# A change to a kernel

A Trainium2 kernel in raw Bass. Each change is traced through the code before it is run; then its result is given, and at the end why.

## The inputs

From the reference program:

~~~python
kernel_name = 'mk_adj_preln_d1_adj_r2_1bc152'
_drawn_inputs = setup_inputs
def setup_inputs(seed: int=0):
    np.random.seed(seed)
    _w = jnp.asarray
    def _rec_inputs():
        import jax
        import jax.numpy as jnp
        _gk = jax.random.key(seed)
        x = -0.0002928 + 1 * jax.random.normal(jax.random.fold_in(_gk, 1), (4096, 256), jnp.float32)
        _w = (1.0 + jnp.arange(4096, dtype=jnp.float32)) ** (-0.5)
        _w = _w / _w.mean()
        _pij = jnp.clip(0.00195312 * _w[:, None] * _w[None, :], 0.0, 1.0)
        _a = jax.random.uniform(jax.random.fold_in(_gk, 2), (4096, 4096)) < _pij
        _a = jnp.logical_or(_a, jnp.swapaxes(_a, -1, -2))
        _a = jnp.logical_or(_a, jnp.eye(4096, dtype=bool))
        _af = _a.astype(jnp.float32)
        _af = _af * jax.random.uniform(jax.random.fold_in(_gk, 3), (4096, 4096), jnp.float32, 0.05, 5.41998)
        adj = _af
        return (x, adj)
    x, adj = _rec_inputs()
    def _L0_gnn_setup():
        import jax, jax.numpy as jnp
        import numpy as np
        N = 4096
        D = 256
        key = jax.random.key(seed)
        ks = jax.random.split(key, 6)
        s = 1.0 / np.sqrt(D)
        return {'x': jax.random.normal(ks[0], (N, D), jnp.float32), 'spatial_encoding': jax.random.normal(ks[1], (N, N), jnp.float32), 'edge_encoding': jax.random.normal(ks[2], (N, N), jnp.float32), 'Wq': jax.random.normal(ks[3], (D, D), jnp.float32) * s, 'bq': jnp.zeros((D,), jnp.float32), 'Wk': jax.random.normal(ks[4], (D, D), jnp.float32) * s, 'bk': jnp.zeros((D,), jnp.float32), 'Wv': jax.random.normal(ks[5], (D, D), jnp.float32) * s, 'bv': jnp.zeros((D,), jnp.float32)}
    _L0_gnn_all = _L0_gnn_setup()
    _L0_gnn_in = {k: v for k, v in _L0_gnn_all.items() if k in ('Wq', 'bq', 'Wk', 'bk', 'Wv', 'bv')}
    del _L0_gnn_all
    return {'x': x, 'adj': adj, 'L0_gnn_Wq': _L0_gnn_in['Wq'], 'L0_gnn_bq': _L0_gnn_in['bq'], 'L0_gnn_Wk': _L0_gnn_in['Wk'], 'L0_gnn_bk': _L0_gnn_in['bk'], 'L0_gnn_Wv': _L0_gnn_in['Wv'], 'L0_gnn_bv': _L0_gnn_in['bv']}
def setup_inputs(seed=0):
    import zlib
    import numpy as np
    out = dict(_drawn_inputs(seed))
    spreads = {'L0_gnn_bq': (0.0, 0.71), 'L0_gnn_bk': (0.0, 0.8), 'L0_gnn_bv': (0.0, 0.1)}
    factors = {}
    for name, (base, spread) in spreads.items():
        noise = np.random.default_rng([zlib.crc32(name.encode()), seed]).standard_normal(out[name].shape)
        drawn = base * np.exp(spread * noise) if base else spread * noise
        out[name] = jnp.asarray(drawn.astype(out[name].dtype))
    for name, factor in factors.items():
        out[name] = (out[name] * factor).astype(out[name].dtype)
    return out
~~~

## The kernel

This version passes the check below. Lines that stand in the diff are not repeated here, as marked.

~~~python
import concourse.bass as bass
from concourse import mybir
from contextlib import ExitStack
def graph_attention_kernel(nc, x_groups, adj_units, w_pack, b_pack, bv, out):
    f32 = mybir.dt.float32
    f32r = mybir.dt.float32r
    ALU = mybir.AluOpType
    ACT = mybir.ActivationFunctionType
    AX = mybir.AxisListType
    P = 128
    D = 256
    DB = D // P
    GROUPS, _, GT, _ = x_groups.shape
    TILES = GROUPS * GT
    BLOCKS, UNITS = adj_units.shape[0], adj_units.shape[1]
    QB = adj_units.shape[4]
    QS = QB // P
# ... lines 18 to 24 stand in the diff
    EPS = 1e-5
    QSCALE = 0.5 * float(D) ** -0.5
    WB = 2 * DB * D + DB * D
    VW = D + 2
    ctx = ExitStack()
    with ctx:
        def sb(name, shape, dt=f32, within=ctx):
            return within.enter_context(nc.sbuf_tensor(name, shape, dt))
        def sem(name):
            return ctx.enter_context(nc.semaphore(name))
        hT = sb("hT", [P, 2, DB, TILES * P], f32r)
        v = sb("v", [P, TILES, D + VW], f32r)
        qhl = sb("qhl", [P, 2, 2, DB, QB], f32r)
        G = sb("G", [P, 2, DB, D], f32r)
        ident = sb("ident", [P, P])
        bv_rows = sb("bv_rows", [P, D])
        acc = sb("acc", [P, BANK])
        row_max = sb("row_max", [P, QS])
        row_shift = sb("row_shift", [P, QS])
        max_rows = sb("max_rows", [P, QS, P])
        m_row = sb("m_row", [P, 2, QB])
        row_terms = sb("row_terms", [P, TILES])
        query_bias = sb("query_bias", [P, DB])
        term_bias = sb("term_bias", [P, 1])
        inv_sum = sb("inv_sum", [P, QS])
        ring_a = sb("ring_a", [P, FIRST, BANK])
# ... lines 51 to 65 stand in the diff
        p_hi = sb("p_hi", [P, PB, KT, QB], f32r)
        p_lo = sb("p_lo", [P, PB, KT, QB], f32r)
        x_res = sb("x_res", [P, QS, D])
        ps = ctx.enter_context(nc.psum_tensor("ps", [P, 8, BANK], f32))
        S_BANK, E_BANK, O_BANK, A_BANK, X_BANK = 0, 2, 4, 6, 7
        HT_BANK, V_BANKS = 2, (4, 6)
        wqk_nat = w_all[:, 0:2 * DB * D].rearrange("p (w o i) -> p w o i", w=2, o=DB)
        wv_nat = w_all[:, 2 * DB * D:WB].rearrange("p (i o) -> p i o", i=DB)
        bq_col = bias_cols[:, 0:DB]
        bk_pair = bias_cols[:, DB:3 * DB].rearrange("p (k n) -> p k n", k=DB)
        def slot(s):
            n = s % RING
# ... lines 78 to 91 stand in the diff
        s_zero = sem("ident_zeroed")
        s_ident = sem("ident_made")
        s_const = sem("constants_made")
        s_nhi = sem("wq_wk_hi_written")
        s_nlo = sem("wq_wk_lo_written")
        s_whi = sem("wv_hi_written")
        s_wlo = sem("wv_lo_written")
        s_bb = sem("bias_products_ready")
        s_g = sem("G_done")
        s_ghi = sem("G_hi_written")
        s_glo = sem("G_lo_written")
        s_bmm = sem("bias_terms_done")
        s_uhi = sem("wq_bk_hi_written")
        s_ulo = sem("wq_bk_lo_written")
        s_stat = sem("bn_stats_done")
# ... lines 107 to 113 stand in the diff
        s_vmm = sem("v_projected")
        s_vhi = sem("v_hi_written")
        s_vlo = sem("v_lo_written")
        s_qmm = sem("q_projected")
        s_qhi = sem("q_hi_written")
        s_qlo = sem("q_lo_written")
# ... lines 120 to 125 stand in the diff
        s_rows = sem("row_max_spread")
        s_bcast = sem("row_max_broadcast")
        s_m = sem("row_max_in_rows")
        s_sub = sem("max_subtracted")
        s_exp = sem("exp_written")
        s_phi = sem("p_hi_written")
        s_plo = sem("p_lo_written")
        s_pv = sem("pv_done")
        s_inv = sem("inv_sum_ready")
        s_xb = sem("x_res_biased")
        s_fin = sem("result_ready")
        block = ctx.enter_context(nc.Block())
        @block.sync
        def _(sp):
            def load_adj(s):
                if s >= RING:
                    sp.wait_ge(s_exp, s - RING + 1)
# ... lines 143 to 151 stand in the diff
                sp.dma_start(x_res[:, :, :], x_groups[b * QS // GT, :, b * QS % GT:b * QS % GT + QS])\
                    .then_inc(s_xr, 16)
# ... lines 154 to 166 stand in the diff
                load_adj(s)
            for g in range(2, GROUPS):
                load_x(g)
                load_adj(2 * g - 2)
# ... lines 171 to 180 stand in the diff
                    load_adj(s)
                b, u = (s - RING) // UNITS, (s - RING) % UNITS
                if b >= 1 and u == 2:
                    store(b - 1)
                if u == 4:
                    if b == 0:
                        sp.wait_ge(s_vmm, TILES // 2)
                    load_x_res(b)
            store(BLOCKS - 1)
            sp.wait_ge(s_out, 16 * BLOCKS)
        @block.gpsimd
        def _(pool):
            nc.gpsimd.memset(ident[:, :], 0.0).then_inc(s_zero, 1)
            pool.wait_ge(s_zero, 1)
            nc.gpsimd.affine_select(out=ident[:, :], in_=ident[:, :], compare_op=ALU.not_equal, fill=1.0,
                                    base=0, pattern=[[-1, P]], channel_multiplier=1).then_inc(s_ident, 1)
            nc.gpsimd.memset(minus_half[:, :], -0.5)
            nc.gpsimd.memset(ones[:, :], 1.0)
            nc.gpsimd.memset(v[:, :, D:VW].bitcast(f32), 1.0).then_inc(s_const, 1)
# ... lines 200 to 220 stand in the diff
                if u == 0:
                    pool.wait_ge(s_m, b + 1)
                m = m_row[:, b % 2].rearrange("p (one q) -> p one q", one=1).broadcast_to([P, KT, QB])
                nc.gpsimd.tensor_tensor(slot_tiles(w), slot_tiles(w), m, ALU.subtract).then_inc(s_sub, 1)
                if u == UNITS - 4:
                    pool.wait_ge(s_xr, 16 * (b + 1))
                    at = bv_rows[:, :].rearrange("p (one d) -> p one d", one=1).broadcast_to([P, QS, D])
                    nc.gpsimd.tensor_tensor(x_res[:, :, :], x_res[:, :, :], at, ALU.add).then_inc(s_xb, 1)
# ... lines 229 to 242 stand in the diff
                for ib in range(DB):
                    for a, c in ((0, 0), (0, 1), (1, 0)):
                        last = nc.tensor.matmul(dst, lhs(a, ib), rhs(c, ib), start=(n == 0), stop=(n == 3 * DB - 1))
                        n += 1
                return last
            def multiply_weights():
                pe.wait_ge(s_nlo, 2)
                for m in range(DB):
                    last = split_product(ps[:, V_BANKS[1], m * D:(m + 1) * D],
                                         lambda a, ob: wqk[:, 0, a, ob, m * P:(m + 1) * P],
                                         lambda a, ob: wqk[:, 1, a, ob, :])
                last.then_inc(s_g, 1)
                pe.wait_ge(s_bb, 1)
                for m in range(DB):
                    for ob in range(DB):
                        nc.tensor.matmul(ps[:, V_BANKS[0], 2 * m:2 * m + 2], wqk_nat[:, 0, ob, m * P:(m + 1) * P],
                                         bk_pair[:, ob, :], start=(ob == 0), stop=(ob == DB - 1))
                for m in range(DB):
                    for ob in range(DB):
                        nc.tensor.matmul(ps[:, V_BANKS[0], 2 * DB + m:2 * DB + m + 1],
                                         wqk_nat[:, 1, ob, m * P:(m + 1) * P],
                                         bq_col[:, ob:ob + 1], start=(ob == 0), stop=(ob == DB - 1))
                for ob in range(DB):
                    last = nc.tensor.matmul(ps[:, V_BANKS[0], 3 * DB:3 * DB + 1], ones[:, :],
                                            bias_products[:, ob:ob + 1], start=(ob == 0), stop=(ob == DB - 1))
                last.then_inc(s_bmm, 1)
            def project_q(b):
                if b == 1:
                    pe.wait_ge(s_qlo, 1)
                if b >= 2:
                    pe.wait_ge(s_red, b - 1)
                for ob in range(DB):
                    last = split_product(ps[:, X_BANK, ob * QB:(ob + 1) * QB],
                                         lambda a, ib: G[:, a, ib, ob * P:(ob + 1) * P],
                                         lambda a, ib: hT[:, a, ib, b * QB:(b + 1) * QB])
# ... lines 278 to 284 stand in the diff
                                         lambda a, ib: hT[:, a, ib, t * P:(t + 1) * P],
                                         lambda c, ib: wv_T[:, c, ib, :])
                last.then_inc(s_vmm, 1)
            def scores(s):
                b, u = s // UNITS, s % UNITS
                if u == 0:
                    pe.wait_ge(s_qlo, b + 1)
                if s >= 2:
                    pe.wait_ge(s_add, s - 1)
                for k in range(KT):
                    at = (KT * u + k) * P
                    last = split_product(ps[:, S_BANK + s % 2, k * QB:(k + 1) * QB],
                                         lambda a, ib: hT[:, a, ib, at:at + P],
# ... lines 298 to 310 stand in the diff
                for i in range(QS):
                    last = nc.tensor.transpose(ps[:, X_BANK, i * P:(i + 1) * P], max_rows[:, i, :], ident[:, :])
                last.then_inc(s_bcast, 1)
            def weigh_values(w):
                b, u = w // UNITS, w % UNITS
                if u == 0 and b > 0:
                    pe.wait_ge(s_fin, b)
                pe.wait_ge(s_plo, w + 1)
                for k in range(KT):
                    n = KT * u + k
                    for i in range(QS):
                        hi = p_hi[:, w % PB, k, i * P:(i + 1) * P]
                        lo = p_lo[:, w % PB, k, i * P:(i + 1) * P]
                        nc.tensor.matmul(ps[:, O_BANK + i, 0:VW], hi, v[:, n, 0:VW], start=(n == 0), stop=False)
                        nc.tensor.matmul(ps[:, O_BANK + i, 0:D], hi, v[:, n, VW:VW + D], start=False, stop=False)
                        last = nc.tensor.matmul(ps[:, O_BANK + i, 0:VW], lo, v[:, n, 0:VW], start=False,
                                                stop=(n == TILES - 1))
                last.then_inc(s_pv, 1)
# ... lines 329 to 351 stand in the diff
                if u == 0 and b <= BLOCKS:
                    turn_max(b - 1)
                if u == 1 and b <= BLOCKS:
# ... lines 355 to 372 stand in the diff
                    act.wait_ge(s_score, UNITS * (b - 1))
                for ob in range(DB):
                    nc.scalar.activation(qhl[:, b % 2, 0, ob, :], ps[:, X_BANK, ob * QB:(ob + 1) * QB], ACT.Identity,
# ... lines 376 to 383 stand in the diff
            act.wait_ge(s_wv, 16)
# ... lines 385 to 390 stand in the diff
            nc.scalar.mul(term_bias[:, :], ps[:, V_BANKS[0], 3 * DB:3 * DB + 1], QSCALE).then_inc(s_uhi, 1)
# ... lines 392 to 402 stand in the diff
                if w >= 2:
                    act.wait_ge(s_plo, w - 1)
                nc.scalar.activation(ps[:, E_BANK + w % 2, :], slot(w), ACT.Exp, scale=2.0).then_inc(s_exp, 1)
            def write_p_hi(w):
                act.wait_ge(s_exp, w + 1)
                if w >= PB:
                    act.wait_ge(s_pv, w - PB + 1)
                nc.scalar.copy(p_hi[:, w % PB], bank_tiles(E_BANK + w % 2)).then_inc(s_phi, 1)
# ... lines 411 to 445 stand in the diff
                    last = nc.vector.scalar_tensor_tensor(qhl[:, b % 2, 1, ob, :],
                                                          ps[:, X_BANK, ob * QB:(ob + 1) * QB],
# ... lines 448 to 458 stand in the diff
                nc.vector.tensor_tensor(slot(s), ps[:, S_BANK + s % 2, :], slot(s), ALU.add).then_inc(s_add, 1)
            def running_max(s):
                b, u = s // UNITS, s % UNITS
# ... lines 462 to 478 stand in the diff
                nc.vector.tensor_tensor(row_shift[:, :], row_max[:, :], term, ALU.add).then_inc(s_shift, 1)
                dve.wait_ge(s_shift, b + 1)
                wide = [a.rearrange("p (i one) -> p i one", one=1).broadcast_to([P, QS, P])
                        for a in (row_shift[:, :], term)]
                nc.vector.tensor_tensor(max_rows[:, :, :], wide[0], wide[1], ALU.subtract).then_inc(s_rows, 1)
            def write_p_lo(w):
                dve.wait_ge(s_phi, w + 1)
                nc.vector.tensor_tensor(p_lo[:, w % PB], bank_tiles(E_BANK + w % 2), p_hi[:, w % PB].bitcast(f32),
                                        ALU.subtract).then_inc(s_plo, 1)
            def finish(b):
                dve.wait_ge(s_pv, UNITS * (b + 1))
                nc.vector.reciprocal(inv_sum[:, :], ps[:, O_BANK:O_BANK + QS, D]).then_inc(s_inv, 1)
                dve.wait_ge(s_inv, b + 1)
                dve.wait_ge(s_xb, b + 1)
                for i in range(QS):
# ... lines 494 to 548 stand in the diff
                    q_lo(b + 1)
def kernel(**inputs):
    import numpy as np
    import concourse.bacc as bacc
    from concourse.bass_utils import run_bass_kernel_spmd
    P, QB, KT, GT = 128, 256, 2, 4
    x = np.asarray(inputs["x"])
    adj = np.asarray(inputs["adj"])
    n, d = x.shape
    wq, wk, wv = (np.asarray(inputs[f"L0_gnn_W{c}"]) for c in "qkv")
    bq, bk, bv = (np.asarray(inputs[f"L0_gnn_b{c}"]) for c in "qkv")
    def halves(a):
        return a.reshape(d // P, P, -1).transpose(1, 0, 2).reshape(P, -1)
    pad = np.zeros((P, d // P, 2), np.float32)
    pad[:, :, 0] = bk.reshape(d // P, P).T
    arrays = {
        "in_x": np.ascontiguousarray(x.reshape(-1, GT, P, d).transpose(0, 2, 1, 3)),
        "in_adj": np.ascontiguousarray(
            adj.reshape(n // QB, QB, n // (KT * P), KT, P).transpose(0, 2, 4, 3, 1)),
        "in_w": np.ascontiguousarray(np.concatenate(
            [halves(wq), halves(wk), halves(wv.T)], axis=1)),
        "in_b": np.ascontiguousarray(np.concatenate([bq.reshape(d // P, P).T, pad.reshape(P, -1)], axis=1)),
        "in_bv": np.ascontiguousarray(bv),
    }
    nc = bacc.Bacc("TRN2", target_bir_lowering=False, num_devices=1)
    args = [nc.dram_tensor(k, a.shape, mybir.dt.from_np(a.dtype), kind="ExternalInput").ap()
            for k, a in arrays.items()]
    out = nc.dram_tensor("out", [n // QB, P, QB // P, d], mybir.dt.float32, kind="ExternalOutput").ap()
    graph_attention_kernel(nc, *args, out)
    result = run_bass_kernel_spmd(nc, [arrays], core_ids=[0])
    return result.results[0]["out"].transpose(0, 2, 1, 3).reshape(n, d)
~~~

## The check

Each version is built for the chip and then run in the instruction-level simulator with its race detector on. The run must end, and the outputs must be finite and agree with the reference within bounds. A version can fail by a data race, a semaphore race, a deadlock, NaN or inf, wrong values, a read of memory that it has not written, or a refusal by the build. The simulator fills memory that was never written with NaN and refuses most reads of bytes that still belong to an earlier tile.

## Change 1, to the kernel above

~~~diff
--- before.py
+++ after.py
@@ -18,7 +18,10 @@
     KT = adj_units.shape[3]
     BANK = KT * QB
     STEPS = BLOCKS * UNITS
-    LAG = UNITS + 4
+    LAG = UNITS + 6
+    HOLD = (STEPS - 5,)
+    WARM = 14
+    XB = 3
     RING = 23
     PB = 3
     FIRST = UNITS
@@ -51,15 +54,21 @@
         with ExitStack() as early:
             wqk = sb("wqk", [P, 2, 2, DB, D], f32r, early)
             w_all = sb("w_all", [P, WB], f32, early)
+        with ExitStack() as later:
+            x_third = sb("x_third", [P, GT, D], f32, later)
+            sb("between", [P, 3, BANK], f32, later)
+            v_full = sb("v_full", [P, 2, 2, D], f32, later)
         ring_b = sb("ring_b", [P, RING - FIRST, BANK])
         with ExitStack() as prelude:
-            x_rows = sb("x_rows", [P, 2, GT, D], f32, prelude)
+            x_pair = sb("x_pair", [P, 2, GT, D], f32, prelude)
             wv_T = sb("wv_T", [P, 2, DB, VW], f32r, prelude)
             stats = sb("stats", [P, GT, 6], f32, prelude)
-            mean_var = sb("mean_var", [P, 2, GT, 2], f32, prelude)
+            mean_var = sb("mean_var", [P, XB, GT, 2], f32, prelude)
             var_eps = sb("var_eps", [P, GT], f32, prelude)
+            minus_mean = sb("minus_mean", [P, GT], f32, prelude)
             minus_half = sb("minus_half", [P, GT], f32, prelude)
-            rstd = sb("rstd", [P, 2, GT], f32, prelude)
+            rstd = sb("rstd", [P, XB, GT], f32, prelude)
+            offset = sb("offset", [P, XB, GT], f32, prelude)
             bias_cols = sb("bias_cols", [P, 3 * DB], f32, prelude)
             ones = sb("ones", [P, P], f32, prelude)
             bias_products = sb("bias_products", [P, DB], f32, prelude)
@@ -78,14 +87,18 @@
             return ring_a[:, n, :] if n < FIRST else ring_b[:, n - FIRST, :]
         def slot_tiles(s):
             return slot(s).rearrange("p (k q) -> p k q", k=KT)
+        def rows(g):
+            return x_third[:, :, :] if g % XB == 2 else x_pair[:, g % XB]
+        def due(s):
+            return None if s in HOLD else s - LAG - sum(h < s for h in HOLD)
         def bank_tiles(n):
             return ps[:, n, :].rearrange("p (k q) -> p k q", k=KT)
-        s_wqk = sem("wq_wk_loaded")
+        s_w = [sem(f"w{c}_loaded") for c in "qk"]
         s_wv = sem("wv_biases_loaded")
         s_bv = sem("bv_loaded")
         s_bc = sem("bias_columns_loaded")
         s_x0 = [sem(f"x_tile_loaded{j}") for j in range(GT)]
-        s_x = [sem(f"x_rows_loaded{b}") for b in range(2)]
+        s_x = [sem(f"x_rows_loaded{b}") for b in range(XB)]
         s_adj = [sem(f"adj_loaded{n}") for n in range(RING)]
         s_xr = sem("x_res_loaded")
         s_out = sem("out_stored")
@@ -107,7 +120,10 @@
         s_mv = sem("mean_var_ready")
         s_ve = sem("var_eps_ready")
         s_rstd = sem("rstd_ready")
+        s_off = sem("offset_ready")
         s_norm = sem("x_normalized")
+        s_norm2 = sem("x_tiles_2_3_normalized")
+        s_vfull = sem("v_copied")
         s_ht = sem("h_transposed")
         s_hhi = sem("h_hi_written")
         s_hlo = sem("h_lo_written")
@@ -120,6 +136,7 @@
         s_score = sem("scores_done")
         s_add = sem("logits_written")
         s_acc = sem("running_max_written")
+        s_cols = sem("key_halves_joined")
         s_turn = sem("max_turned")
         s_red = sem("row_max_reduced")
         s_shift = sem("row_max_shifted")
@@ -143,9 +160,11 @@
                 sp.dma_start(slot(s), adj_units[s // UNITS, s % UNITS].rearrange("p k q -> p (k q)"))\
                     .then_inc(s_adj[s % RING], 16)
             def load_x(g):
-                if g >= 2:
-                    sp.wait_ge(s_ht, DB * (g - 2) + DB)
-                sp.dma_start(x_rows[:, g % 2], x_groups[g]).then_inc(s_x[g % 2], 16)
+                if g == 2:
+                    sp.wait_ge(s_g, 1)
+                if g >= XB:
+                    sp.wait_ge(s_ht, DB * (g - XB + 1))
+                sp.dma_start(rows(g), x_groups[g]).then_inc(s_x[g % XB], 16)
             def load_x_res(b):
                 if b > 0:
                     sp.wait_ge(s_out, 16 * b)
@@ -154,13 +173,9 @@
             def store(b):
                 sp.wait_ge(s_fin, b + 1)
                 sp.dma_start(out[b], x_res[:, :, :]).then_inc(s_out, 16)
-            for j in range(2):
-                sp.dma_start(x_rows[:, 0, j], x_groups[0, :, j]).then_inc(s_x0[j], 16)
-            sp.dma_start(w_all[:, 0:2 * DB * D], w_pack[:, 0:2 * DB * D]).then_inc(s_wqk, 16)
-            for j in range(2, GT):
-                sp.dma_start(x_rows[:, 0, j], x_groups[0, :, j]).then_inc(s_x0[j], 16)
+            for j in range(GT):
+                sp.dma_start(rows(0)[:, j], x_groups[0, :, j]).then_inc(s_x0[j], 16)
             sp.dma_start(w_all[:, 2 * DB * D:], w_pack[:, 2 * DB * D:WB]).then_inc(s_wv, 16)
-            sp.dma_start(bias_cols[:, :], b_pack).then_inc(s_bc, 16)
             load_x(1)
             sp.dma_start(bv_rows[:, :], bass.AP(bv.tensor, 0, [[0, P], [1, D]])).then_inc(s_bv, 16)
             for s in range(2):
@@ -171,10 +186,13 @@
                 load_adj(2 * g - 1)
             for s in range(2 * GROUPS - 2, FIRST):
                 load_adj(s)
-            sp.wait_ge(s_ulo, 1)
             sp.wait_ge(s_glo, 1)
             sp.wait_ge(s_bmm, 1)
-            for s in range(FIRST, RING):
+            sp.wait_ge(s_ht, DB * (GROUPS - 2))
+            for s in range(FIRST, RING - 2):
+                load_adj(s)
+            sp.wait_ge(s_vlo, 2 * GROUPS)
+            for s in range(RING - 2, RING):
                 load_adj(s)
             for s in range(RING, STEPS + UNITS):
                 if s < STEPS:
@@ -200,21 +218,28 @@
             pool.wait_ge(s_const, 1)
             def make_rstd(g):
                 pool.wait_ge(s_mv, g + 1)
-                nc.gpsimd.tensor_scalar(var_eps[:, :], mean_var[:, g % 2, :, 1], EPS, 1.0, ALU.add, ALU.mult)\
+                nc.gpsimd.tensor_scalar(var_eps[:, :], mean_var[:, g % XB, :, 1], EPS, 1.0, ALU.add, ALU.mult)\
                     .then_inc(s_ve, 1)
-                pool.wait_ge(s_ve, g + 1)
-                nc.gpsimd.tensor_tensor(rstd[:, g % 2], var_eps[:, :], minus_half[:, :], ALU.pow).then_inc(s_rstd, 1)
-            def normalize(g):
+                nc.gpsimd.tensor_scalar(minus_mean[:, :], mean_var[:, g % XB, :, 0], -1.0, 0.0, ALU.mult, ALU.add)\
+                    .then_inc(s_ve, 1)
+                pool.wait_ge(s_ve, 2 * g + 2)
+                nc.gpsimd.tensor_tensor(rstd[:, g % XB], var_eps[:, :], minus_half[:, :], ALU.pow).then_inc(s_rstd, 1)
                 pool.wait_ge(s_rstd, g + 1)
-                for j in range(GT):
-                    last = nc.gpsimd.tensor_scalar(x_rows[:, g % 2, j], x_rows[:, g % 2, j],
-                                                   mean_var[:, g % 2, j, 0:1], rstd[:, g % 2, j:j + 1],
-                                                   ALU.subtract, ALU.mult)
-                last.then_inc(s_norm, 1)
+                nc.gpsimd.tensor_tensor(offset[:, g % XB], minus_mean[:, :], rstd[:, g % XB], ALU.mult)\
+                    .then_inc(s_off, 1)
+            def v_lo(g, pair):
+                pool.wait_ge(s_vhi, 2 * g + pair + 1)
+                t = GT * g + 2 * pair
+                nc.gpsimd.tensor_tensor(v[:, t:t + 2, VW:VW + D], v_full[:, pair], v[:, t:t + 2, 0:D].bitcast(f32),
+                                        ALU.subtract).then_inc(s_vlo, 1)
             make_rstd(0)
-            for g in range(1, GROUPS):
-                make_rstd(g)
-                normalize(g)
+            make_rstd(1)
+            make_rstd(2)
+            for g in range(GROUPS):
+                v_lo(g, 0)
+                v_lo(g, 1)
+                if g + XB < GROUPS:
+                    make_rstd(g + XB)
             pool.wait_ge(s_bv, 16)
             for w in range(STEPS):
                 b, u = w // UNITS, w % UNITS
@@ -229,14 +254,18 @@
         @block.tensor
         def _(pe):
             pe.wait_ge(s_ident, 1)
+            for _ in range(WARM):
+                nc.tensor.transpose(ps[:, X_BANK, 0:P], ident[:, :], ident[:, :])
             def transpose_h(g):
                 pe.wait_ge(s_norm, g + 1)
+                if g == 0:
+                    pe.wait_ge(s_norm2, 1)
                 for ib in range(DB):
                     if g > 0:
-                        pe.wait_ge(s_hlo, DB * (g - 1) + ib + 1)
+                        pe.wait_ge(s_hlo, g)
                     for j in range(GT):
                         last = nc.tensor.transpose(ps[:, HT_BANK + ib, j * P:(j + 1) * P],
-                                                   x_rows[:, g % 2, j, ib * P:(ib + 1) * P], ident[:, :])
+                                                   rows(g)[:, j, ib * P:(ib + 1) * P], ident[:, :])
                     last.then_inc(s_ht, 1)
             def split_product(dst, lhs, rhs):
                 n = 0
@@ -278,7 +307,7 @@
                 last.then_inc(s_qmm, 1)
             def project_v(g, pair):
                 if g > 0:
-                    pe.wait_ge(s_vlo, 2 * (g - 1) + pair + 1)
+                    pe.wait_ge(s_vhi, 2 * (g - 1) + pair + 1)
                 for n in range(2):
                     t = GT * g + 2 * pair + n
                     last = split_product(ps[:, V_BANKS[pair] + n, 0:VW],
@@ -298,13 +327,12 @@
                                          lambda c, ib: qhl[:, b % 2, c, ib, :])
                 last.then_inc(s_score, 1)
             def turn_max(b):
-                pe.wait_ge(s_acc, b + 1)
+                pe.wait_ge(s_cols, b + 1)
                 if b + 1 < BLOCKS:
                     pe.wait_ge(s_qlo, b + 2)
                 for i in range(QS):
-                    for k in range(KT):
-                        last = nc.tensor.transpose(ps[:, X_BANK, (i * KT + k) * P:(i * KT + k + 1) * P],
-                                                   acc[:, k * QB + i * P:k * QB + (i + 1) * P], ident[:, :])
+                    last = nc.tensor.transpose(ps[:, X_BANK, i * P:(i + 1) * P], max_rows[:, i, :],
+                                               ident[:, :])
                 last.then_inc(s_turn, 1)
             def spread_max(b):
                 pe.wait_ge(s_rows, b + 1)
@@ -329,23 +357,26 @@
             multiply_weights()
             transpose_h(0)
             pe.wait_ge(s_glo, 1)
-            pe.wait_ge(s_hlo, DB)
+            pe.wait_ge(s_hlo, 1)
             project_q(0)
+            pe.wait_ge(s_ulo, 1)
+            project_v(0, 0)
             project_q(1)
-            pe.wait_ge(s_ulo, 1)
-            for g in range(GROUPS):
+            transpose_h(1)
+            scores(0)
+            pe.wait_ge(s_qlo, 2)
+            project_v(0, 1)
+            scores(1)
+            for g in range(1, GROUPS):
                 if g + 1 < GROUPS:
                     transpose_h(g + 1)
-                if g > 0:
-                    pe.wait_ge(s_hlo, DB * g + DB)
+                pe.wait_ge(s_hlo, g + 1)
                 project_v(g, 0)
                 scores(2 * g)
-                if g == 0:
-                    pe.wait_ge(s_qlo, 2)
                 project_v(g, 1)
                 scores(2 * g + 1)
             pe.wait_ge(s_vlo, 2 * GROUPS)
-            for s in range(FIRST, STEPS + LAG):
+            for s in range(FIRST, STEPS + LAG + len(HOLD)):
                 b, u = s // UNITS, s % UNITS
                 if s < STEPS:
                     scores(s)
@@ -355,18 +386,33 @@
                     spread_max(b - 1)
                 if u == UNITS // 2 and b + 1 < BLOCKS:
                     project_q(b + 1)
-                if s >= LAG:
-                    weigh_values(s - LAG)
+                if s not in HOLD and due(s) >= 0:
+                    weigh_values(due(s))
         @block.scalar
         def _(act):
-            act.wait_ge(s_wqk, 16)
             for w in range(2):
+                nc.scalar.dma_start(w_all[:, w * DB * D:(w + 1) * DB * D], w_pack[:, w * DB * D:(w + 1) * DB * D])\
+                    .then_inc(s_w[w], 16)
+            nc.scalar.dma_start(bias_cols[:, :], b_pack).then_inc(s_bc, 16)
+            for w in range(2):
+                act.wait_ge(s_w[w], 16)
                 nc.scalar.copy(wqk[:, w, 0], wqk_nat[:, w]).then_inc(s_nhi, 1)
             def h_hi(g):
-                for ib in range(DB):
-                    act.wait_ge(s_ht, DB * g + ib + 1)
-                    nc.scalar.activation(hT[:, 0, ib, g * GT * P:(g + 1) * GT * P], ps[:, HT_BANK + ib, :],
-                                         ACT.Relu).then_inc(s_hhi, 1)
+                if g == 0:
+                    for ib in range(DB):
+                        act.wait_ge(s_ht, ib + 1)
+                        last = nc.scalar.activation(hT[:, 0, ib, 0:GT * P], ps[:, HT_BANK + ib, :], ACT.Relu)
+                else:
+                    act.wait_ge(s_ht, DB * g + DB)
+                    last = nc.scalar.activation(hT[:, 0, :, g * GT * P:(g + 1) * GT * P],
+                                                ps[:, HT_BANK:HT_BANK + DB, :], ACT.Relu)
+                last.then_inc(s_hhi, 1)
+            def normalize(g, tiles):
+                act.wait_ge(s_off, g + 1)
+                for j in tiles:
+                    last = nc.scalar.activation(rows(g)[:, j], rows(g)[:, j], ACT.Identity,
+                                                bias=offset[:, g % XB, j:j + 1], scale=rstd[:, g % XB, j:j + 1])
+                return last
             def q_hi(b):
                 act.wait_ge(s_qmm, b + 1)
                 if b >= 2:
@@ -376,8 +422,11 @@
                                          bias=query_bias[:, ob:ob + 1]).then_inc(s_qhi, 1)
             def v_hi(g, pair):
                 act.wait_ge(s_vmm, 2 * g + pair + 1)
+                if g > 0:
+                    act.wait_ge(s_vlo, 2 * (g - 1) + pair + 1)
                 t = GT * g + 2 * pair
                 at = ps[:, V_BANKS[pair]:V_BANKS[pair] + 2, :]
+                nc.scalar.copy(v_full[:, pair], at[:, :, 0:D])
                 nc.scalar.copy(v[:, t:t + 2, 0:D], at[:, :, 0:D])
                 nc.scalar.activation(row_terms[:, t:t + 2], at[:, :, D], ACT.Identity, bias=term_bias[:, :],
                                      scale=QSCALE).then_inc(s_vhi, 1)
@@ -385,6 +434,7 @@
             nc.scalar.copy(wv_T[:, 0, :, 0:D], wv_nat).then_inc(s_whi, 1)
             act.wait_ge(s_g, 1)
             nc.scalar.mul(G[:, 0], ps[:, V_BANKS[1], :].rearrange("p (i o) -> p i o", i=DB), QSCALE).then_inc(s_ghi, 1)
+            normalize(0, range(GT // 2, GT)).then_inc(s_norm2, 1)
             act.wait_ge(s_bmm, 1)
             nc.scalar.copy(wv_T[:, 0, :, D:VW], ps[:, V_BANKS[0], 0:2 * DB].rearrange("p (i n) -> p i n", n=2))
             nc.scalar.mul(query_bias[:, :], ps[:, V_BANKS[0], 2 * DB:3 * DB], QSCALE)
@@ -392,11 +442,18 @@
             h_hi(0)
             act.wait_ge(s_uhi, 1)
             q_hi(0)
+            act.wait_ge(s_wlo, 1)
+            v_hi(0, 0)
             q_hi(1)
-            for g in range(GROUPS):
+            h_hi(1)
+            v_hi(0, 1)
+            normalize(2, range(GT)).then_inc(s_norm, 1)
+            for g in range(1, GROUPS):
                 if g + 1 < GROUPS:
                     h_hi(g + 1)
                 v_hi(g, 0)
+                if g + 2 < GROUPS:
+                    normalize(g + 2, range(GT)).then_inc(s_norm, 1)
                 v_hi(g, 1)
             def exponential(w):
                 act.wait_ge(s_sub, w + 1)
@@ -411,35 +468,40 @@
             def keep_max(b):
                 act.wait_ge(s_bcast, b + 1)
                 nc.scalar.copy(m_row[:, b % 2], ps[:, X_BANK, 0:QB]).then_inc(s_m, 1)
-            for s in range(FIRST, STEPS + LAG):
+            for s in range(FIRST, STEPS + LAG + len(HOLD)):
                 b, u = s // UNITS, s % UNITS
-                if LAG - 1 <= s < STEPS + LAG - 1:
-                    write_p_hi(s - LAG + 1)
+                if s not in HOLD and 0 <= due(s) + 1 < STEPS:
+                    write_p_hi(due(s) + 1)
                 if u == 1 and b <= BLOCKS:
                     keep_max(b - 1)
-                if LAG - 2 <= s < STEPS + LAG - 2:
-                    exponential(s - LAG + 2)
+                if s not in HOLD and 0 <= due(s) + 2 < STEPS:
+                    exponential(due(s) + 2)
                 if u == UNITS // 2 and b + 1 < BLOCKS:
                     q_hi(b + 1)
         @block.vector
         def _(dve):
+            def tile_stats(g, j):
+                if g == 0:
+                    dve.wait_ge(s_x0[j], 16)
+                elif j == 0:
+                    dve.wait_ge(s_x[g % XB], 16 * (g // XB + (1 if g % XB else 0)))
+                nc.vector.bn_stats(stats[:, j], rows(g)[:, j]).then_inc(s_stat, 1)
             def group_stats(g):
-                for j in range(GT):
-                    if g == 0:
-                        dve.wait_ge(s_x0[j], 16)
-                    elif j == 0:
-                        dve.wait_ge(s_x[g % 2], 16 * ((g + 1) // 2) if g % 2 else 16 * (g // 2))
-                    nc.vector.bn_stats(stats[:, j], x_rows[:, g % 2, j]).then_inc(s_stat, 1)
                 dve.wait_ge(s_stat, GT * g + GT)
                 for j in range(GT):
-                    last = nc.vector.bn_aggr(mean_var[:, g % 2, j], stats[:, j])
+                    last = nc.vector.bn_aggr(mean_var[:, g % XB, j], stats[:, j])
                 last.then_inc(s_mv, 1)
+            def normalize(g, tiles):
+                dve.wait_ge(s_rstd, g + 1)
+                for j in tiles:
+                    last = nc.vector.tensor_scalar(rows(g)[:, j], rows(g)[:, j], mean_var[:, g % XB, j, 0:1],
+                                                   rstd[:, g % XB, j:j + 1], ALU.subtract, ALU.mult)
+                last.then_inc(s_norm, 1)
             def h_lo(g):
-                for ib in range(DB):
-                    dve.wait_ge(s_hhi, DB * g + ib + 1)
-                    hi, lo = (hT[:, a, ib, g * GT * P:(g + 1) * GT * P] for a in range(2))
-                    nc.vector.scalar_tensor_tensor(lo, ps[:, HT_BANK + ib, :], 0.0, hi.bitcast(f32), ALU.max,
-                                                   ALU.subtract).then_inc(s_hlo, 1)
+                dve.wait_ge(s_hhi, g + 1)
+                hi, lo = (hT[:, a, :, g * GT * P:(g + 1) * GT * P] for a in range(2))
+                nc.vector.scalar_tensor_tensor(lo, ps[:, HT_BANK:HT_BANK + DB, :], 0.0, hi.bitcast(f32), ALU.max,
+                                               ALU.subtract).then_inc(s_hlo, 1)
             def q_lo(b):
                 dve.wait_ge(s_qhi, DB * b + DB)
                 for ob in range(DB):
@@ -448,11 +510,6 @@
                                                           query_bias[:, ob:ob + 1], qhl[:, b % 2, 0, ob, :].bitcast(f32),
                                                           ALU.add, ALU.subtract)
                 last.then_inc(s_qlo, 1)
-            def v_lo(g, pair):
-                dve.wait_ge(s_vhi, 2 * g + pair + 1)
-                t = GT * g + 2 * pair
-                nc.vector.tensor_tensor(v[:, t:t + 2, VW:VW + D], ps[:, V_BANKS[pair]:V_BANKS[pair] + 2, 0:D],
-                                        v[:, t:t + 2, 0:D].bitcast(f32), ALU.subtract).then_inc(s_vlo, 1)
             def add_adj(s):
                 dve.wait_ge(s_score, s + 1)
                 dve.wait_ge(s_adj[s % RING], 16 * (s // RING + 1))
@@ -462,17 +519,21 @@
                 if u == 0:
                     return
                 dve.wait_ge(s_add, s + 1)
-                if u == UNITS - 1 and b > 0:
-                    dve.wait_ge(s_turn, b)
                 kept = acc[:, :] if b == 0 else ps[:, A_BANK, :]
                 first = slot(s - 1) if u == 1 else kept
                 to = acc[:, :] if u == UNITS - 1 else kept
                 last = nc.vector.tensor_tensor(to, first, slot(s), ALU.max)
                 if u == UNITS - 1:
                     last.then_inc(s_acc, 1)
+                    dve.wait_ge(s_acc, b + 1)
+                    if b > 0:
+                        dve.wait_ge(s_bcast, b)
+                    halves = acc[:, :].rearrange("p (k i n) -> p k i n", k=KT, i=QS)
+                    nc.vector.tensor_tensor(max_rows[:, :, :], halves[:, 0], halves[:, 1], ALU.max)\
+                        .then_inc(s_cols, 1)
             def reduce_max(b):
                 dve.wait_ge(s_turn, b + 1)
-                nc.vector.tensor_reduce(out=row_max[:, :], in_=ps[:, X_BANK, :].rearrange("p (i k) -> p i k", i=QS),
+                nc.vector.tensor_reduce(out=row_max[:, :], in_=ps[:, X_BANK, 0:QB].rearrange("p (i k) -> p i k", i=QS),
                                         axis=AX.X, op=ALU.max).then_inc(s_red, 1)
                 term = row_terms[:, QS * b:QS * b + QS]
                 dve.wait_ge(s_red, b + 1)
@@ -494,55 +555,65 @@
                     last = nc.vector.scalar_tensor_tensor(x_res[:, i], ps[:, O_BANK + i, 0:D], inv_sum[:, i:i + 1],
                                                           x_res[:, i], ALU.mult, ALU.add)
                 last.then_inc(s_fin, 1)
-            group_stats(0)
+            for j in range(GT // 2):
+                tile_stats(0, j)
             for w in range(2):
                 dve.wait_ge(s_nhi, w + 1)
                 nc.vector.tensor_tensor(wqk[:, w, 1], wqk_nat[:, w], wqk[:, w, 0].bitcast(f32),
                                         ALU.subtract).then_inc(s_nlo, 1)
-            dve.wait_ge(s_rstd, 1)
-            for j in range(GT):
-                last = nc.vector.tensor_scalar(x_rows[:, 0, j], x_rows[:, 0, j], mean_var[:, 0, j, 0:1],
-                                               rstd[:, 0, j:j + 1], ALU.subtract, ALU.mult)
-            last.then_inc(s_norm, 1)
+            for j in range(GT // 2, GT):
+                tile_stats(0, j)
+            group_stats(0)
             dve.wait_ge(s_bc, 16)
             nc.vector.tensor_tensor(bias_products[:, :], bq_col, bk_pair[:, :, 0], ALU.mult).then_inc(s_bb, 1)
             dve.wait_ge(s_whi, 1)
             nc.vector.tensor_tensor(wv_T[:, 1, :, 0:D], wv_nat, wv_T[:, 0, :, 0:D].bitcast(f32),
                                     ALU.subtract).then_inc(s_wlo, 1)
-            group_stats(1)
             dve.wait_ge(s_ghi, 1)
             nc.vector.scalar_tensor_tensor(G[:, 1], ps[:, V_BANKS[1], :].rearrange("p (i o) -> p i o", i=DB), QSCALE,
                                            G[:, 0].bitcast(f32), ALU.mult, ALU.subtract).then_inc(s_glo, 1)
+            normalize(0, range(GT // 2))
+            for j in range(GT):
+                tile_stats(1, j)
+            group_stats(1)
             h_lo(0)
             dve.wait_ge(s_uhi, 1)
             nc.vector.tensor_tensor(wv_T[:, 1, :, D:VW], ps[:, V_BANKS[0], 0:2 * DB].rearrange("p (i n) -> p i n", n=2),
                                     wv_T[:, 0, :, D:VW].bitcast(f32), ALU.subtract).then_inc(s_ulo, 1)
+            normalize(1, range(GT))
             q_lo(0)
+            for j in range(GT):
+                tile_stats(2, j)
+            group_stats(2)
             q_lo(1)
-            for g in range(GROUPS):
+            h_lo(1)
+            for j in range(GT):
+                tile_stats(3, j)
+            add_adj(0)
+            group_stats(3)
+            for g in range(1, GROUPS):
                 if g + 1 < GROUPS:
                     h_lo(g + 1)
-                if g > 0:
-                    add_adj(2 * g - 1)
-                if g + 2 < GROUPS:
-                    group_stats(g + 2)
-                v_lo(g, 0)
-                if g > 0:
-                    running_max(2 * g - 1)
+                add_adj(2 * g - 1)
+                if g + XB < GROUPS:
+                    for j in range(GT):
+                        tile_stats(g + XB, j)
+                running_max(2 * g - 1)
+                if g + XB < GROUPS:
+                    group_stats(g + XB)
                 add_adj(2 * g)
-                v_lo(g, 1)
                 running_max(2 * g)
             add_adj(FIRST - 1)
-            for s in range(FIRST, STEPS + LAG + 1):
+            for s in range(FIRST, STEPS + LAG + len(HOLD) + 1):
                 b, u = s // UNITS, s % UNITS
-                if s - LAG >= UNITS and (s - LAG) % UNITS == 0:
-                    finish((s - LAG) // UNITS - 1)
+                if s not in HOLD and due(s) > 0 and due(s) % UNITS == 0:
+                    finish(due(s) // UNITS - 1)
                 if s - 1 < STEPS:
                     running_max(s - 1)
                 if u == 1 and b <= BLOCKS:
                     reduce_max(b - 1)
-                if LAG - 1 <= s < STEPS + LAG - 1:
-                    write_p_lo(s - LAG + 1)
+                if s not in HOLD and 0 <= due(s) + 1 < STEPS:
+                    write_p_lo(due(s) + 1)
                 if s < STEPS:
                     add_adj(s)
                 if u == UNITS // 2 and b + 1 < BLOCKS:
~~~

### Trace

1. The diff, hunk by hunk.
- Constants: `LAG` = UNITS+6, `HOLD`, `WARM` = 14, `XB` = 3.
- SBUF: `x_third`, `between`, `v_full` reuse the `early` region, later `ring_b`. `x_pair`, `minus_mean`, `offset` sit in `prelude`.
- Helpers and semaphores: `rows`, `due`; `s_w`, `s_off`, `s_norm2`, `s_vfull`, `s_cols`.
- SP: `load_x` depth 3, weights and biases moved to the ACT queue, `ring_b` loads split at RING-2.
- Pool: `make_rstd` also makes `offset`; `normalize` leaves; `v_lo` arrives.
- PE: warm-up transposes into bank 7, new prologue order, `project_v` waits on `s_vhi`, `turn_max` reads `max_rows`.
- ACT: two DMAs per weight half, merged `h_hi`, `normalize`, `v_full` copy.
- DVE: stats split, `s_rstd` wait moved, merged `h_lo`, key halves joined into `max_rows`, loops by `due`.

2. Overlay bytes per partition. `wqk` is 8192 and `w_all` 1536*4 = 6144, so 14336. `later` is 4096+6144+4096 = 14336, and `ring_b` is 7*2048 = 14336. `x_third` lies on `wqk[:,0]` and ring slots 16-17; `v_full` lies on `w_all` floats 512-1535 and slots 21-22.

3. Does the group 2 DMA overwrite `wqk` in use? `if g == 2: sp.wait_ge(s_g, 1)`; `s_g` follows PE's last product over `wqk`, and PE had waited `s_nlo` 2, after DVE's reads. For g = 3 the wait is `s_ht` 2, for g = 7 it is 10, the transposes of group 4. Slots 16-20 wait `s_ht` 2*6 = 12, so group 5, the last user of `x_third`, is out. `sp.wait_ge(s_vlo, 2 * GROUPS)` closes slots 21 and 22.

4. Does `v_full` overwrite wk or wv in use? The first write is ACT `v_hi(0, 0)`, after `act.wait_ge(s_bmm, 1)` (PE's reads of wk) and `act.wait_ge(s_wlo, 1)` (DVE's read of wv). For g > 0, `act.wait_ge(s_vlo, 2 * (g - 1) + pair + 1)` follows Pool's read of that pair: g = 1 asks 1 and 2, g = 7 asks 13 and 14. Pool touches only SBUF here, so its operands are legal. Closed.

5. Can `s_norm` be met by different increments? DVE gives 1 and 2, ACT gives 3 to 8. ACT `normalize(2)` stands after `h_hi(1)`, which waits `s_ht` 4, and that follows PE's wait on `s_norm` 2. The order is fixed. Tiles 2 and 3 of group 0 have their own `s_norm2`, which `transpose_h(0)` awaits.

6. `s_x` counts: g = 1 and 2 ask 16; g = 3 asks 16*(1+0) = 16 on `s_x[0]`, which group 0 never touches; g = 7 asks 16*(2+1) = 48 on `s_x[1]`, its third load after 1 and 4. They agree.

7. PSUM in the prologue. `project_v(0, 0)` takes banks 4-5 after `s_ulo`, which follows both readers of the bias terms. `project_v(0, 1)` takes banks 6-7 after `s_glo` and `s_qlo` 2, so G and both q products are read. The warm-up writes bank 7 on PE alone, before `project_q(0)` on the same engine. Later pairs wait `s_vhi`, attached to ACT's last read, and Pool no longer reads PSUM. No collision.

8. Prologue progress. PE: weights, h(0), q(0), v(0,0), q(1), h(1), scores(0), then `s_qlo` 2. DVE reaches `q_lo(1)` after group 2's stats, whose load needs only `s_g`. ACT runs q(0), v(0,0), q(1), h(1), v(0,1) in a matching order. No cycle.

9. `max_rows` now has two writers on DVE. The joining write waits `s_bcast` b, so the previous spread has been read; the later spread write follows `s_turn` b+1 through `s_red`. `acc` is now read only by DVE, the joining read after `s_acc`, so the removed `s_turn` wait loses nothing there. HOLD is s = 251: with 256 steps `due(279)` = 279-22-1 = 256, so the final `finish` runs inside the DVE range ending at 280.

10. Removed waits on DVE. Formerly `dve.wait_ge(s_rstd, 1)` stood before `bias_products ... .then_inc(s_bb, 1)`. `s_rstd` comes from Pool, after `pool.wait_ge(s_const, 1)`. Now that wait sits in `normalize(0, ...)`, after the `s_glo` write. What else did the old place order? Pool's constants: `nc.gpsimd.memset(ones[:, :], 1.0)` is issued after the instruction that raises `s_ident`, and only the following `v` memset raises `s_const`.

11. Who reads `ones`? PE in `multiply_weights`: `nc.tensor.matmul(..., ones[:, :], bias_products[:, ob:ob + 1], ...)`. The waits before it are `s_ident` 1, `s_nlo` 2 and `s_bb` 1. `s_ident` precedes the `ones` memset in Pool's order, so it says nothing of it.

12. Does `s_nlo` or `s_bb` carry a Pool edge by another way? DVE before `s_bb` now waits only `s_x0[0..3]`, `s_nhi` 1 and 2, `s_stat` 4 and `s_bc`. The `s_x0`, `s_w` and `s_bc` increments are DMAs issued by SP and ACT with no earlier wait on Pool. `s_nhi` is ACT after `s_w`. `s_stat` is DVE itself. `group_stats(0)` raises `s_mv` toward Pool and waits for nothing back. ACT's first Pool wait, `s_off` 1, comes after `act.wait_ge(s_g, 1)`; PE passes from `s_g` to the `ones` matmul with no wait on ACT. The PE program begins with `s_ident`, the warm-up, then `multiply_weights()`, all printed. The edge is gone.

13. Could timing make it an order? Pool's memset comes early and PE's read waits for weight DMAs, so the values are probably right. The Trainium skill's overview says engines run independently and synchronize only through semaphores, and that unsynced concurrent access to one memory is a real hazard. The 14 warm-up transposes add delay, not an edge. The pair write `ones` / read `ones` is therefore unordered on every schedule.

14. Weighing. Overlays, semaphore counts, PSUM banks and progress close. The one fault is the lost Pool-to-PE edge on `ones`, carried until now only by DVE's `s_rstd` wait before `s_bb`. It arises in the prologue, before anything else could fail, and a race detector should report it as a data race. The remaining doubt is whether the detector judges by order or by overlap in time.

Verdict before the run: it fails with a data race (chance of passing: 12 in 100).

### Result

The version failed with a data race.

~~~text
RaceCondition: Single-core race (core 0)
READ(ones) without proper synchronization with prior op WRITE(ones) which is Pool instruction #9, but this READ is only synchronized with Pool instructions through #7.
Prior Instruction I-637 :  PL Memset out=[dt.float32@ones_set:[[128, 128], [1, 128]]] mode=Const constant=1065353216 
Current Instruction I-1072 :  PE Matmult out=[dt.float32@ps_set+2054:[[4096, 128], [1, 1]]] in=[dt.float32@bias_products_set:[[2, 128], [1, 1]], dt.float32@ones_set:[[128, 128], [1, 128]]] start_tensor_calc=True stop_tensor_calc=False tile_size=(128, 128) tile_position=(0, 0) 
~~~

## Why change 1 failed

Another version passed the same check. Against the failing version:

~~~diff
--- before.py
+++ after.py
@@ -220,6 +220,8 @@
                 pool.wait_ge(s_mv, g + 1)
                 nc.gpsimd.tensor_scalar(var_eps[:, :], mean_var[:, g % XB, :, 1], EPS, 1.0, ALU.add, ALU.mult)\
                     .then_inc(s_ve, 1)
+                if g > 0:
+                    pool.wait_ge(s_off, g)
                 nc.gpsimd.tensor_scalar(minus_mean[:, :], mean_var[:, g % XB, :, 0], -1.0, 0.0, ALU.mult, ALU.add)\
                     .then_inc(s_ve, 1)
                 pool.wait_ge(s_ve, 2 * g + 2)
@@ -282,6 +284,7 @@
                                          lambda a, ob: wqk[:, 1, a, ob, :])
                 last.then_inc(s_g, 1)
                 pe.wait_ge(s_bb, 1)
+                pe.wait_ge(s_const, 1)
                 for m in range(DB):
                     for ob in range(DB):
                         nc.tensor.matmul(ps[:, V_BANKS[0], 2 * m:2 * m + 2], wqk_nat[:, 0, ob, m * P:(m + 1) * P],
@@ -484,6 +487,7 @@
                 if g == 0:
                     dve.wait_ge(s_x0[j], 16)
                 elif j == 0:
+                    dve.wait_ge(s_mv, g)
                     dve.wait_ge(s_x[g % XB], 16 * (g // XB + (1 if g % XB else 0)))
                 nc.vector.bn_stats(stats[:, j], rows(g)[:, j]).then_inc(s_stat, 1)
             def group_stats(g):
~~~

The message names a PE matmul reading `ones` and a Pool memset writing it. The reader is in `multiply_weights`: `nc.tensor.matmul(..., ones[:, :], bias_products[:, ob:ob + 1], ...)`. PE's only direct Pool wait before it is `pe.wait_ge(s_ident, 1)`, raised by `affine_select`, ahead of `nc.gpsimd.memset(ones[:, :], 1.0)`; hence "only synchronized with Pool instructions through #7" against a write that is #9.

In the passing kernel the edge was indirect. DVE executed `dve.wait_ge(s_rstd, 1)` before raising `s_bb`; Pool raises `s_rstd` after `pool.wait_ge(s_const, 1)`; PE waits `s_bb`. The change moves the `s_rstd` wait into `normalize(0, ...)`, after the `s_glo` write, so `s_bb` no longer carries it.

The repair's `pe.wait_ge(s_const, 1)` cures this. `s_const` rises on the `v` memset issued after `ones`, and the GPSIMD page has an instruction complete only when all eight cores are done, each going on after its own share.

The deciding rule is the overview page's: engines run in parallel and only semaphores order them. The edge is missing on a chip too, yet the early memset probably lands before the weight DMAs and warm-up let PE read. Whether a value would go wrong is not run.

The trace in hindsight. Steps 10 to 12 decided it and match the message. Step 1's "two DMAs per weight half" is false: the loop issues one per matrix, two in all. Its "weights and biases moved to the ACT queue" is too wide: the wv part of `w_all` and `bv` stay on SP. Step 7's "Pool no longer reads PSUM" is false: the earlier reader was DVE's `v_lo`.

Step 14's "The one fault" is not established. Nothing tested rewriting `minus_mean` after the `offset` read, or `stats` for group 3 after group 2's `bn_aggr`; whether the checker objects to either is not run. The recounted overlays, `s_x` counts and `due(279)` = 256 hold. The result settles the detector doubt: it judged by synchronization.

To carry over. When a wait is moved later in one engine's program, list every semaphore that engine raises between the old and new places and ask which other engines took their order with a third engine's writes through them.
